# A change to a kernel

A Trainium2 kernel in raw Bass. Each change is traced through the code before it is run; then its result is given, and at the end why.

## The inputs

From the reference program:

~~~python
kernel_name = 'mk_audio_tower_d2_tok_aud1d256_r4_25022c'
~~~

The reference program's inputs, by name, type and shape:

~~~text
x: float32 [64, 8192]
L0_tok_w1: float32 [16, 2, 3]
L0_tok_b1: float32 [16]
L0_tok_g1: float32 [16]
L0_tok_be1: float32 [16]
L0_tok_m1: float32 [16]
L0_tok_v1: float32 [16]
L0_tok_w2: float32 [64, 16, 3]
L0_tok_b2: float32 [64]
L0_tok_g2: float32 [64]
L0_tok_be2: float32 [64]
L0_tok_m2: float32 [64]
L0_tok_v2: float32 [64]
L0_tok_wq: float32 [8, 64]
L0_tok_bq: float32 [8]
L0_tok_wk: float32 [8, 64]
L0_tok_bk: float32 [8]
L0_tok_wv: float32 [64, 64]
L0_tok_bv: float32 [64]
L0_tok_gamma: float32 []
L0_tok_w3: float32 [128, 64, 4]
L0_tok_b3: float32 [128]
L0_tok_g3: float32 [128]
L0_tok_be3: float32 [128]
L0_tok_m3: float32 [128]
L0_tok_v3: float32 [128]
L0_attn_norm1_g: float32 [64]
L0_attn_norm1_b: float32 [64]
L0_attn_Wq: float32 [64, 64]
L0_attn_Wkv: float32 [64, 64]
L0_attn_Wproj: float32 [64, 64]
L0_attn_bproj: float32 [64]
L0_attn_norm2_g: float32 [64]
L0_attn_norm2_b: float32 [64]
L0_attn_W1: float32 [256, 64]
L0_attn_b1: float32 [256]
L0_attn_W2: float32 [64, 256]
L0_attn_b2: float32 [64]
L0_ffn_gate_w: float32 [64, 16]
L0_ffn_gate_b: float32 [16]
L0_ffn_w1: float32 [16, 64, 128]
L0_ffn_b1: float32 [16, 128]
L0_ffn_w2: float32 [16, 128, 64]
L0_ffn_b2: float32 [16, 64]
L0_ffn_gamma: float32 [64]
L0_ffn_beta: float32 [64]
L1_attn_WQ: float32 [64, 512]
L1_attn_WK: float32 [64, 512]
L1_attn_WV: float32 [64, 512]
L1_attn_Wout: float32 [512, 64]
L1_attn_bout: float32 [64]
L1_ffn_router_w: float32 [32, 64]
L1_ffn_router_b: float32 [32]
L1_ffn_W1: float32 [32, 64, 16]
L1_ffn_b1: float32 [32, 16]
L1_ffn_W2: float32 [32, 16, 64]
L1_ffn_b2: float32 [32, 64]
~~~

## The kernel

This version passes the check below. Parts that the changes do not touch are left out, as marked.

~~~python
from contextlib import ExitStack
import concourse.bass as bass
from concourse import mybir
F32 = mybir.dt.float32
F32R = mybir.dt.float32r
BF16 = mybir.dt.bfloat16
U32 = mybir.dt.uint32
ACT = mybir.ActivationFunctionType
ALU = mybir.AluOpType
AX = mybir.AxisListType.X
P = 128
S = 64
C = 64
L = 4096
EPS = 1e-5
GS = 8
NG = S // GS
POOL1, POOL2 = 8, 4
L1 = L // POOL1
# ... lines 20 to 24 left out
EXPERTS1, F1 = 32, 16
HID1 = EXPERTS1 * F1
# ... lines 27 to 37 stand in the diff
COLS += [("gatew", EXPERTS0), ("gatebr", EXPERTS0), ("iota16", EXPERTS0), ("eb1", EXPERTS0),
         ("eb2", C), ("gamr", C), ("betr", C)]
COLS += [("wqT", HEADS * C), ("wkT", HEADS * P), ("wvT", HEADS * P), ("wout", HEADS * C), ("boutr", C)]
COLS += [("routw", EXPERTS1), ("routbr", EXPERTS1), ("iota32", EXPERTS1), ("fw1", HID1), ("fb1", 4),
         ("fw2", 4 * C), ("fb2", C), ("sel32", HID1), ("eye2", C)]
NCOL = sum(w for _, w in COLS)
AT = {}
for _n, _w in COLS:
    AT[_n] = (sum(w for _, w in COLS[:[n for n, _ in COLS].index(_n)]), _w)
class Step:
    def __init__(self, nc, ctx, m, name, per=1):
# ... lines 49 to 58 left out
    def at(self, r, k=None):
        return r * self.per + (self.start + (self.per if k is None else k))
def col(m, name, rows=slice(0, P)):
    a, w = AT[name]
    return m.cst[rows, a:a + w]
def settle(eng, m):
    eng.sem_inc(m.waited, 1)
class Memory:
    pass
def tokenizer(nc, ctx, m):
    def sb(name, shape, dt=F32):
        return m.mem.enter_context(nc.sbuf_tensor(name, shape, dt))
    def step(name, per=1):
# ... lines 72 to 88 stand in the diff
    row_max = sb("t_rmax", [P, GS])
    neg_max = sb("t_nmax", [P, GS])
# ... lines 91 to 117 stand in the diff
    scale_sb = step("scale_sb", 2)
    prob_sb = step("prob_sb")
    half_sb = step("half_sb")
    probT_ps = step("probT_ps")
    probT_sb = step("probT_sb")
    attn_ps = step("attn_ps")
    x3_sb = step("x3_sb")
    conv3_ps = step("conv3_ps")
    h_sb = step("h0_sb")
# ... lines 127 to 326 stand in the diff
            eng.wait_ge(half_sb.sem, half_sb.at(g - 1))
            eng.tensor_scalar(row_scale[:, :], rec[:, :], col(m, "gamma"), None, ALU.mult).then_inc(scale_sb.sem, 1)
            eng.wait_ge(scale_sb.sem, scale_sb.at(g))
            eng.wait_ge(probT_ps.sem, probT_ps.at(g - 1))
# ... lines 331 to 397 stand in the diff
        eng.bn_stats(m.stat[:, bass.ds(g * n + s, 1), :], h[:, bass.ds(g * n + s, 1), :]).then_inc(done, 1)
def norm(name, twice=False, after=None):
    def make(nc, ctx, m):
        diff, m2, dd, var, dev, tmp, mean, rstd, rstd2 = m.norm_tiles
        own = ctx.enter_context(nc.semaphore(f"{name}_parts"))
        var_sb = ctx.enter_context(nc.semaphore(f"{name}_var"))
        std_sb = ctx.enter_context(nc.semaphore(f"{name}_std"))
        ready = ctx.enter_context(nc.semaphore(f"{name}_ready"))
# ... lines 406 to 408 left out
        def dve(eng):
            eng.wait_ge(stat_sem, stat_value)
            st = m.stat
            eng.tensor_tensor(diff[:, :], st[:, :, 1], st[:, :, 4], ALU.subtract).then_inc(own, 1)
# ... lines 413 to 441 left out
    def __init__(self, nc, ctx, name, n, mem=None):
        self.hi, self.lo, self.f = ((mem or ctx).enter_context(nc.sbuf_tensor(f"{name}_{k}", [P, n], dt))
                                    for k, dt in (("hi", F32R), ("lo", F32R), ("f", F32)))
        self.sem = ctx.enter_context(nc.semaphore(name + "_split"))
    def make(self, eng, src, scale=None):
# ... lines 447 to 451 left out
def lagged(eng, n, ahead, rest, early=0):
    for g in range(1 + early):
        ahead(g, g % 2)
    rest(0, 0, 2, False)
    rest(1, 1, 2, True)
    with eng.Fori(1, n // 2 - 1) as i:
        rest(2 * i, 0, 2, True)
        rest(2 * i + 1, 1, 2, True)
    rest(n - 2, 0, 1, True)
    rest(n - 1, 1, 0, True)
    rest(n, 0, None, True)
class Turned:
    def __init__(self, nc, ctx, m, name, src, bank, keep=None):
        self.nc, self.m, self.src, self.bank, self.keep = nc, m, src, bank, keep
        sb = lambda n, s, dt=F32: m.mem.enter_context(nc.sbuf_tensor(f"{name}_{n}", s, dt))
# ... lines 467 to 472 left out
        def step(n, per=1):
            return Step(nc, ctx, m, f"{name}_{n}", per)
# ... lines 475 to 485 left out
        last, scale = self.xc[b][:, :, :], self.rstd
# ... lines 487 to 510 left out
    def dve(self, eng, g, b):
        eng.wait_ge(self.hi_sb.sem, self.hi_sb.at(g))
        eng.tensor_tensor(self.xs[b][64:P, :], self.m.ps[64:P, self.bank, :],
                          self.xs[b][64:P, :].bitcast(F32), ALU.subtract).then_inc(self.lo_sb.sem, 1)
def attention0(nc, ctx, m):
    def sb(name, shape, dt=F32):
        return m.mem.enter_context(nc.sbuf_tensor("a0_" + name, shape, dt))
    def step(name, per=1):
        return Step(nc, ctx, m, "a0_" + name, per)
    m.rounds = TG
    HD = C // HEADS
    SCALE = float(HD) ** -0.5
    T = Turned(nc, ctx, m, "a0", m.h, 0, keep=m.y)
# ... lines 524 to 526 left out
    tok = [sb(f"tok{b}", [P, TS, P]) for b in range(2)]
# ... lines 528 to 540 left out
    once = ctx.enter_context(nc.semaphore("a0_set_once"))
# ... lines 542 to 547 left out
    k_turn, k_sb = step("k_turn"), step("k_sb")
    q_turn, q_sb = step("q_turn"), step("q_sb")
# ... lines 550 to 552 left out
    attn_ps, attn_sb = step("attn_ps"), step("attn_sb")
    y_ps, x1_sb = step("y_ps"), step("x1_sb")
    x1_stat = step("x1_stat", TS)
    before = (m.h_last.sem, m.h_last.at(m.h_rounds))
    m.stat_last = (x1_stat.sem, x1_stat.at(TG - 1))
    def pool(eng):
        def ahead(g, b):
            T.pool(eng, g, b)
        def rest(g, b, left, back):
# ... lines 562 to 571 left out
            eng.tensor_copy(v0[b][:, :, 0:HD], tok[b][:, :, 0:HD]).then_inc(v0_sb.sem, 1)
# ... lines 573 to 576 left out
            eng.tensor_tensor(qs[:, :, :].rearrange("p s (h d) -> p (s h) d", d=HD),
                              qe[:, :, :].rearrange("p s (h d) -> p (s h) d", d=HD),
                              qrec[:, :].unsqueeze(2).broadcast_to([P, TS * HEADS, HD]),
                              ALU.mult).then_inc(q_soft.sem, 1)
            eng.wait_ge(local_rec.sem, local_rec.at(g))
            eng.wait_ge(p_turn.sem, p_turn.at(g - 1))
            eng.tensor_tensor(lprob[:, :, :], lex[:, :, :], lrec[:, :].unsqueeze(2).broadcast_to([P, TS, P]),
                              ALU.mult).then_inc(local_prob.sem, 1)
            eng.wait_ge(k_rec.sem, k_rec.at(g))
# ... lines 586 to 591 stand in the diff
        eng.memset(aT[C:C + 1, :], 1.0).then_inc(once, 1)
        eng.wait_ge(once, 3)
        eng.wait_ge(*T.norm)
        lagged(eng, TG, ahead, rest, early=1)
    def pe(eng):
# ... lines 597 to 610 left out
        def ahead(g, b):
            T.pe(eng, g, b)
            project(g, b)
# ... lines 614 to 621 left out
        def turn(g, b):
# ... lines 623 to 697 left out
        def ahead(g, b):
            T.dve(eng, g, b)
            tokens(g, b)
# ... lines 701 to 747 left out
        def count(g):
            eng.wait_ge(x1_sb.sem, x1_sb.at(g))
            stats(eng, m, m.y, g, TS, x1_stat.sem)
# ... lines 751 to 787 left out
        def ahead(g, b):
            T.act(eng, g, b, proj_ps)
            project(g, b)
# ... lines 791 to 835 left out
def mlp0(nc, ctx, m):
    def sb(name, shape, dt=F32):
        return m.mem.enter_context(nc.sbuf_tensor("m0_" + name, shape, dt))
    def step(name, per=1):
        return Step(nc, ctx, m, "m0_" + name, per)
    m.rounds = TG
    T = Turned(nc, ctx, m, "m0", m.y, 0)
    w1 = m.split["wm1"]
    hid = [[sb(f"hid{b}{n}", [P, NT]) for n in range(2)] for b in range(2)]
    bias = sb("bias", [P, 2])
# ... lines 846 to 849 left out
    out_ps, h_sb, h_stat = step("out_ps"), step("h_sb"), step("h_stat", TS)
    before = m.stat_last
    m.h_last, m.h_rounds, m.stat_last = h_sb, TG - 1, (h_stat.sem, h_stat.at(TG - 1))
    def pool(eng):
        def ahead(g, b):
            T.pool(eng, g, b)
            sl = bass.ds(g * TS, TS)
            settle(eng, m)
            eng.tensor_tensor(m.h[:, sl, :], m.h[:, sl, :], m.y[:, sl, :], ALU.add).then_inc(base_sb.sem, 1)
            eng.wait_ge(base_sb.sem, base_sb.at(g, 1))
            settle(eng, m)
            eng.tensor_tensor(m.h[:, sl, :], m.h[:, sl, :],
                              col(m, "bm2r").unsqueeze(1).broadcast_to([P, TS, C]), ALU.add).then_inc(base_sb.sem, 1)
# ... lines 863 to 883 left out
        def rest(g, b, left, back):
            if left is not None:
                hidden(g, b)
            if left:
                T.pe(eng, g + 1, 1 - b)
            if back:
                out(g - 1, 1 - b)
# ... lines 891 to 918 left out
        def rest(g, b, left, back):
            for c in range(0 if left is None else 2):
                eng.wait_ge(hid_ps.sem, hid_ps.at(g, c + 1))
                eng.wait_ge(out_ps.sem, out_ps.at(g - 2))
                nc.scalar.activation(hid[b][c][:, :], m.ps[:, 1 + c, :], ACT.Gelu,
                                     bias=bias[:, c:c + 1]).then_inc(hid_sb.sem, 1)
                if c == 0 and left:
                    T.act(eng, g + 1, 1 - b, hid_ps)
# ... lines 927 to 931 left out
    def sb(name, shape, dt=F32):
        return m.mem.enter_context(nc.sbuf_tensor("e0_" + name, shape, dt))
    def step(name, per=1):
        return Step(nc, ctx, m, "e0_" + name, per)
    m.rounds = TG
    E, RING = EXPERTS0, 3
    T = Turned(nc, ctx, m, "e0", m.h, 0)
    gate = m.split["gatew"]
    w1_hi, w1_lo = m.ew1_hi, m.ew1_lo
    w2 = m.ew2_sb
# ... lines 942 to 956 left out
    yc_sb, yn_sb, h_sb, h_stat = step("yc_sb"), step("yn_sb", 2), step("h_sb"), step("h_stat", TS)
# ... lines 958 to 961 left out
    before = m.stat_last
# ... lines 963 to 965 left out
    def rounds(eng, rest, ahead, finish=None):
# ... lines 967 to 1087 left out
        def ahead(g, b, k):
            if k in (0, None):
                T.dve(eng, g, b)
            if k in (1, None):
                choose(g)
            if k in (2, None):
                soften(g)
# ... lines 1095 to 1153 left out
        def soften(g):
            eng.wait_ge(gexp_sb.sem, gexp_sb.at(g))
            eng.tensor_scalar(den[:, :], gexp[:, :], 1.0, None, ALU.add).then_inc(soft_sb.sem, 1)
            eng.wait_ge(soft_sb.sem, soft_sb.at(g, 1))
            eng.reciprocal(g1[:, :], den[:, :]).then_inc(soft_sb.sem, 1)
            eng.wait_ge(soft_sb.sem, soft_sb.at(g, 2))
            eng.tensor_tensor(g2[:, :], gexp[:, :], g1[:, :], ALU.mult).then_inc(soft_sb.sem, 1)
# ... lines 1161 to 1189 left out
        def ahead(g, b, k):
            if k in (0, None):
                T.act(eng, g, b, hid_ps)
            if k in (1, None):
                eng.wait_ge(gap_sb.sem, gap_sb.at(g))
                eng.wait_ge(soft_sb.sem, soft_sb.at(g - 1))
                nc.scalar.activation(gexp[:, :], gap[:, :], ACT.Exp).then_inc(gexp_sb.sem, 1)
# ... lines 1197 to 1223 left out
    def sb(name, shape, dt=F32):
        return m.mem.enter_context(nc.sbuf_tensor("a1_" + name, shape, dt))
    def step(name, per=1):
        return Step(nc, ctx, m, "a1_" + name, per)
    m.rounds = TG
    H, V, W = HEADS, C + 1, 96
    T = Turned(nc, ctx, m, "a1", m.h, 0)
# ... lines 1231 to 1235 left out
    ex = [sb(f"ex{b}", [P, H, P]) for b in range(2)]
    prob = [sb(f"prob{b}", [P, H, P]) for b in range(2)]
# ... lines 1238 to 1244 left out
    score_ps, max_sb, diff_sb, exp_sb = step("score_ps", TS), step("max_sb", TS), step("diff_sb", TS), step("exp_sb", TS)
    turn_ps, prob_sb = step("turn_ps", TS), step("prob_sb", TS)
    sum_ps, rec_sb, part_sb = step("sum_ps", TS), step("rec_sb", TS), step("part_sb", TS)
    add_sb, h_sb, h_stat = step("add_sb", 3 * TS), step("h_sb", TS), step("h_stat", TS)
    before = m.stat_last
    m.h_last, m.h_rounds, m.stat_last = h_sb, TG - 1, (h_stat.sem, h_stat.at(TG - 1))
    weights = ((w_a, m.ps[:, 2, :], float(C / H) ** -0.5), (w_m, m.ps[:, 3, :], 1.0))
    def rounds(eng, order, turned, piece=None, early=0, prepare=None, **parts):
# ... lines 1253 to 1255 left out
        for n, at in enumerate(places):
            slots[at] = (lambda g, b, n=n: piece(g, b, n)) if piece else None
        def rest(g, b, first=False, more=True):
# ... lines 1259 to 1275 left out
        rest(0, 0, first=True)
# ... lines 1277 to 1439 left out
        for w, src, scale in weights:
# ... lines 1441 to 1444 left out
def experts1(nc, ctx, m):
    def sb(name, shape, dt=F32):
        return m.mem.enter_context(nc.sbuf_tensor("e1_" + name, shape, dt))
    def step(name, per=1):
        return Step(nc, ctx, m, "e1_" + name, per)
    m.rounds = TG
    E, NC = EXPERTS1, HID1 // P
    T = Turned(nc, ctx, m, "e1", m.h, 0)
    rout, w1 = m.split["routw"], m.split["fw1"]
# ... lines 1454 to 1460 left out
    sel_sb, zeros = (ctx.enter_context(nc.semaphore("e1_" + n)) for n in ("sel", "zeros"))
# ... lines 1462 to 1465 left out
    half_ps, half_sb, out_ps, res_sb = step("half_ps"), step("half_sb"), step("out_ps"), step("res_sb")
# ... lines 1467 to 1539 left out
        def ahead(g, b):
            T.pe(eng, g, b)
            eng.wait_ge(rout.sem, 3)
            eng.wait_ge(w1.sem, 3)
            eng.wait_ge(sel_sb, 1)
            eng.wait_ge(zeros, 3)
# ... lines 1546 to 1577 left out
        def rest(g, b, left, back):
            if left is not None:
                choose(g, b)
            if left:
                T.dve(eng, g + 1, 1 - b)
            if left is not None:
                turned_hot(g, b)
            if back:
                result(g - 1, 1 - b)
# ... lines 1587 to 1592 left out
    def act(eng):
        def rest(g, b, left, back):
            if back:
                for c in range(NC):
# ... lines 1597 to 1599 left out
                    nc.scalar.activation(hid[c][:, :], m.ps[:, 2 + c, :], ACT.Relu,
                                         bias=m.cst[:, AT["fb1"][0] + c:AT["fb1"][0] + c + 1]).then_inc(hid_sb.sem, 1)
# ... lines 1602 to 1607 left out
            if left is not None:
# ... lines 1609 to 1612 left out
                nc.scalar.activation(hotT[b][0:E, :], m.ps[0:E, 1, :], ACT.Identity).then_inc(hotT_sb.sem, 1)
# ... lines 1614 to 1618 left out
def audio_tower_kernel(nc, x, cst, ew1, ew2, out):
    with ExitStack() as ctx:
        m = Memory()
        m.x, m.ended, m.raised, m.ahead_of_stores = x, [], [], []
        m.cst = ctx.enter_context(nc.sbuf_tensor("cst", [P, NCOL], F32))
        m.h = ctx.enter_context(nc.sbuf_tensor("h", [P, S, C], F32))
        m.y = ctx.enter_context(nc.sbuf_tensor("y", [P, S, C], F32))
        m.stat = ctx.enter_context(nc.sbuf_tensor("stat", [P, S, 6], F32))
# ... lines 1627 to 1632 stand in the diff
        m.dve_pre = ctx.enter_context(nc.semaphore("dve_pre"))
        m.out, m.ew1, m.ew2 = out, ew1, ew2
        m.norm_tiles = [ctx.enter_context(nc.sbuf_tensor(f"norm_{n}", [P, S], F32)) for n in
                        ("diff", "m2", "dd", "var", "dev", "tmp", "mean", "rstd", "rstd2")]
        m.split = {n: Split(nc, ctx, n, AT[n][1]) for n in ("wkv2", "wq2", "wtok", "wm1", "gatew", "routw", "fw1")}
        m.ew1_hi = ctx.enter_context(nc.sbuf_tensor("ew1_hi", [P, EXPERTS0 * F0], F32R))
        m.ew1_lo = ctx.enter_context(nc.sbuf_tensor("ew1_lo", [P, EXPERTS0 * F0], F32R))
        m.ew1_f = ctx.enter_context(nc.sbuf_tensor("ew1_f", [P, EXPERTS0 * F0], F32))
# ... lines 1641 to 1651 stand in the diff
                m.steps = []
                phases.append(make(nc, ctx, m))
            m.ended += m.steps
# ... lines 1655 to 1661 stand in the diff
                eng.sem_inc(sem, 16)
# ... lines 1663 to 1666 left out
        def _(eng):
            eng.memset(m.ew2_sb[:, EXPERTS0 * C:], 0.0).then_inc(m.ew2_pad, 1)
            eng.memset(m.eps[:, :], EPS).then_inc(m.eps_sem, 1)
# ... lines 1670 to 1673 left out
        def _(eng):
# ... lines 1675 to 1678 left out
        def _(eng):
# ... lines 1680 to 1683 left out
        def _(eng):
# ... lines 1685 to 1689 left out
def constants(i):
    import numpy as np
    c = np.zeros((P, NCOL), np.float32)
    def put(name, a, row=0):
        at, w = AT[name]
        a = np.asarray(a)
        a = a.reshape(a.shape[0], -1)
        c[row:row + a.shape[0], at:at + a.shape[1]] = a
    def rows(name, v):
        put(name, np.broadcast_to(np.asarray(v).reshape(1, -1), (P, np.asarray(v).size)))
    def tok(n):
        return np.asarray(i["L0_tok_" + n])
    put("ident", np.eye(P, dtype=np.float32))
    rows("g1r", np.tile(tok("g1"), 8)), rows("v1r", np.tile(tok("v1"), 8))
    rows("g2r", np.tile(tok("g2"), 2)), rows("v2r", np.tile(tok("v2"), 2))
    for n, reps in ((1, 8), (2, 2), (3, 1)):
        for k in ("b", "m", "g", "be", "v"):
            put(f"{k}{n}", np.tile(tok(f"{k}{n}"), reps)[:, None])
    w1, w2, w3 = (tok(n) for n in ("w1", "w2", "w3"))
# ... lines 1709 to 1735 stand in the diff
    import numpy as np
# ... lines 1737 to 1739 left out
    x = np.asarray(inputs["x"]).reshape(S, 2, L)
    ew1, ew2 = expert_layout(inputs)
    arrays = {"x_dram": np.pad(x, ((0, 0), (0, 0), (1, 1))), "cst_dram": constants(inputs),
# ... lines 1743 to 1748 left out
def more_constants(i, put, rows):
# ... lines 1750 to 1762 left out
    wq, wkv = a0("Wq").T, a0("Wkv").T
# ... lines 1764 to 1792 left out
    w1 = np.asarray(i["L0_ffn_w1"]).transpose(1, 0, 2).reshape(C, EXPERTS0 * F0)
    return np.concatenate([w1, w1]), np.asarray(i["L0_ffn_w2"]).transpose(1, 0, 2).reshape(F0, EXPERTS0 * C)
~~~

## The check

Each version is built for the chip and then run in the instruction-level simulator with its race detector on. The run must end, and the outputs must be finite and agree with the reference within bounds. A version can fail by a data race, a semaphore race, a deadlock, NaN or inf, wrong values, a read of memory that it has not written, or a refusal by the build. The simulator fills memory that was never written with NaN and refuses most reads of bytes that still belong to an earlier tile. The race detector takes semaphore waits and drains, with what follows from them, as order. Queue order serves between TensorE's matmuls and transposes, except in the row-tile case below; on another engine it does not order a compute instruction's write after an earlier compute instruction's read, whatever the distance. It also counts as data races, when nothing orders them, two engines on one PSUM bank and 32-partition quadrant, reads included; two matmuls from different row tiles of one tiling mode into one bank and quadrant; and two Pool instructions in which different Q7 cores both read or both write the same 16 partitions, the cores being counted from each operand's start partition. A wait on an engine's compute instruction covers its earlier compute instructions. Most reads of SBUF or PSUM bytes last written under another tensor's name are refused, padding included.

## Change 1, to the kernel above

~~~diff
--- before.py
+++ after.py
@@ -27,11 +27,11 @@
 MLP = 256
 SHUT = 2.0 ** 100
 HALVES = (slice(0, P // 2), slice(P // 2, P))
-COLS = [("ident", P)]
-COLS += [("g1r", P), ("v1r", P), ("w1", P), ("g2r", P), ("v2r", P), ("w2", P)]
+COLS = [("g1r", P), ("v1r", P), ("w1", P), ("g2r", P), ("v2r", P)]
 COLS += [(n + str(i), 1) for i in (1, 2, 3) for n in ("b", "m", "g", "be", "v")]
-COLS += [("gamma", 1), ("wq0", P), ("wq1", P), ("wk", P), ("bq0", 1), ("bq1", 1), ("bk", 1),
-         ("wv", P), ("bvr", P), ("w3", 8 * P)]
+COLS += [("gamma", 1), ("bv", 1), ("bq", 1), ("bk", 1)]
+TOK_A = sum(w for _, w in COLS)
+COLS += [("ident", P), ("w2", 3 * P), ("wq", P), ("wk", P), ("wv", P), ("w3", 4 * P)]
 TOK_END = sum(w for _, w in COLS)
 COLS += [("n1g", 1), ("n1b", 1), ("wkv2", P), ("wq2", P), ("wtok", P), ("wproj", C), ("headmask", C),
          ("n2g", 1), ("n2b", 1), ("wm1", MLP), ("bm1", 2), ("wm2", 2 * C), ("bm2r", C)]
@@ -72,17 +72,17 @@
         return Step(nc, ctx, m, name, per)
     m.rounds = NG
     NP = GS // 2
-    PAIRS = (1, 2, 3, 0)
-    TAPS = ((1, 0, L1 - 1), (0, 0, L1), (0, 1, L1 - 1))
-    K2 = 96
-    x_in = [sb(f"x_in{b}", [K2, L]) for b in range(2)]
+    H2 = L // 2
+    Q = L1 // 8
+    K1 = 48
+    x_in = [sb(f"x_in{b}", [64 + K1, H2]) for b in range(2)]
     c1_max = [sb(f"c1_max{b}", [P, L1]) for b in range(2)]
-    c2_in = [sb(f"c2_in{b}", [K2, NP, L1]) for b in range(2)]
+    c1 = [sb(f"c1{b}", [P, L1 + 2]) for b in range(2)]
     c2_max = sb("c2_max", [P, NP * P])
-    x2 = sb("x2", [P, NP * P])
+    x2 = [sb(f"x2{b}", [P, NP * P]) for b in range(2)]
     x3 = sb("x3", [P, NP, P + 2])
-    qk = sb("qk", [P, 3, NP * P])
-    v_tok = sb("v_tok", [P, NP, P])
+    q_sb, k_sb = sb("t_q", [P, NP * P]), sb("t_k", [P, NP * P])
+    v_tok = [sb(f"v_tok{b}", [P, NP, P]) for b in range(2)]
     ex = sb("t_ex", [P, GS, P])
     prob = sb("t_prob", [P, GS, P])
     probT = sb("t_probT", [P, GS, P])
@@ -91,27 +91,25 @@
     row_sum = sb("t_rsum", [P, GS])
     rec = sb("t_rec", [P, GS])
     row_scale = sb("t_rscale", [P, GS])
-    w1s, w2s = sb("w1s", [P, P]), sb("w2s", [P, P])
+    w1s, w2s = sb("w1s", [P, P]), sb("w2s", [P, 3, P])
     r1, r2 = sb("r1", [P, P]), sb("r2", [P, P])
     rr = sb("rr", [P, 3])
     sc = sb("sc", [P, 3])
     bi = sb("bi", [P, 3])
+    gbv = sb("gbv", [P, 1])
     x_sem = [ctx.enter_context(nc.semaphore(f"x_loaded{b}")) for b in range(2)]
-    x_pad = [ctx.enter_context(nc.semaphore(f"x_padded{b}")) for b in range(2)]
-    c2_pad = ctx.enter_context(nc.semaphore("c2_padded"))
+    padded = ctx.enter_context(nc.semaphore("edges_zeroed"))
     std = ctx.enter_context(nc.semaphore("norm_std"))
     prep = ctx.enter_context(nc.semaphore("norm_folded"))
+    w2_sb = ctx.enter_context(nc.semaphore("w2_folded"))
     conv1_ps = step("conv1_ps", 4)
     conv1_max = step("conv1_max", 4)
-    pooled1 = step("pooled1", 3 * (NP - 1))
-    pooled1_last = step("pooled1_last", 3)
-    conv2_ps = step("conv2_ps", NP)
-    conv2_max = step("conv2_max", NP)
+    pooled1 = step("pooled1")
+    conv2_ps = step("conv2_ps")
+    conv2_max = step("conv2_max", 2)
     pooled2 = step("pooled2")
-    qkv_ps = step("qkv_ps", 4)
-    qk_sb = step("qk_sb", 2)
-    k_sb = step("t_k_sb")
-    v_sb = step("v_sb")
+    qkv_ps = step("qkv_ps", 3)
+    qkv_sb = step("qkv_sb", 3)
     energy_ps = step("energy_ps")
     negmax = step("negmax", 2)
     exp_sb = step("exp_sb", GS)
@@ -127,200 +125,186 @@
     h_stat = step("h0_stat", GS)
     m.stat_last = (h_stat.sem, h_stat.at(NG - 1))
     m.h_last, m.h_rounds = h_sb, NG - 1
+    m.attended = (x3_sb.sem, x3_sb.at(NG - 1))
+    def second(g):
+        return not isinstance(g, int) or g >= 2
     def sp(eng):
         def load(g, b, j):
             if j is not None:
                 eng.wait_ge(conv1_ps.sem, conv1_ps.at(g - 2))
-            for k in range(3):
-                if k == 2 and j is None:
-                    eng.wait_ge(x_pad[b], 2)
-                rows = m.x[bass.ds(g * GS, GS), :, k:k + L].rearrange("s c l -> (s c) l")
-                eng.dma_start(x_in[b][16 * k:16 * k + 16, :], rows).then_inc(x_sem[b], 16)
+            for r in range(2):
+                for k in range(3):
+                    rows = m.x[bass.ds(g * GS, GS), :, r * H2 + k:r * H2 + k + H2].rearrange("s c l -> (s c) l")
+                    a = 64 * r + 16 * k
+                    eng.dma_start(x_in[b][a:a + 16, :], rows).then_inc(x_sem[b], 16)
         load(0, 0, None)
+        m.load_rest(eng)
         load(1, 1, None)
         m.load_layers(eng)
         with eng.Fori(1, NG // 2) as i:
             load(2 * i, 0, i)
             load(2 * i + 1, 1, i)
     def pool(eng):
-        eng.wait_ge(m.eps_sem, 1)
         for b in range(2):
-            if b:
-                eng.wait_ge(x_pad[0], 2)
-            eng.memset(x_in[b][32:64, :], 0.0).then_inc(x_pad[b], 1)
-        eng.wait_ge(x_pad[1], 2)
-        for b in range(2):
-            if b:
-                eng.wait_ge(c2_pad, 2)
-            eng.memset(c2_in[b][0:32, :, 0:1], 0.0).then_inc(c2_pad, 1)
-            eng.wait_ge(c2_pad, 2 * b + 1)
-            eng.memset(c2_in[b][64:96, :, L1 - 1:L1], 0.0).then_inc(c2_pad, 1)
-        eng.wait_ge(c2_pad, 4)
-        eng.memset(x3[:, :, 0:1], 0.0).then_inc(c2_pad, 1)
-        eng.memset(x3[:, :, P + 1:P + 2], 0.0).then_inc(c2_pad, 1)
-        eng.wait_ge(c2_pad, 6)
-        def relu1(g, b):
-            p, q = NP - 1, 32 * (NP - 1)
-            eng.wait_ge(conv1_max.sem, conv1_max.at(g))
-            eng.wait_ge(conv2_ps.sem, conv2_ps.at(g - 2))
-            eng.wait_ge(half_sb.sem, half_sb.at(g - 2))
-            for k, (to, of, n) in enumerate(TAPS):
-                settle(eng, m)
-                eng.tensor_scalar(c2_in[b][32 * k:32 * k + 32, p, to:to + n], c1_max[b][q:q + 32, of:of + n],
-                                  bi[q:q + 32, 0:1], 0.0, ALU.add, ALU.max).then_inc(pooled1_last.sem, 1)
-                eng.wait_ge(pooled1_last.sem, pooled1_last.at(g, k + 1))
+            eng.memset(c1[b][:, 0:1], 0.0).then_inc(padded, 1)
+            eng.memset(c1[b][:, L1 + 1:L1 + 2], 0.0).then_inc(padded, 1)
+        eng.memset(x3[:, :, 0:1], 0.0).then_inc(padded, 1)
+        eng.memset(x3[:, :, P + 1:P + 2], 0.0).then_inc(padded, 1)
         def rest(g, b, left, back):
-            if left is None:
-                return
-            half = slice(GS // 2, GS)
-            if left:
-                relu1(g + 1, 1 - b)
-            eng.wait_ge(scale_sb.sem, scale_sb.at(g))
-            eng.wait_ge(probT_ps.sem, probT_ps.at(g - 1))
-            eng.tensor_tensor(prob[:, half, :], ex[:, half, :], row_scale[:, half].unsqueeze(2).broadcast_to([P, GS // 2, P]),
-                              ALU.mult).then_inc(half_sb.sem, 1)
-        eng.wait_ge(prep, 6)
-        lagged(eng, NG, relu1, rest)
+            if back:
+                half = slice(GS // 2, GS)
+                eng.wait_ge(scale_sb.sem, scale_sb.at(g - 1))
+                eng.wait_ge(probT_ps.sem, probT_ps.at(g - 2))
+                eng.tensor_tensor(prob[:, half, :], ex[:, half, :],
+                                  row_scale[:, half].unsqueeze(2).broadcast_to([P, GS // 2, P]),
+                                  ALU.mult).then_inc(half_sb.sem, 1)
+        lagged(eng, NG, lambda g, b: None, rest)
     def pe(eng):
         def conv1(g, b, h):
             if h == 0:
-                eng.wait_ge(x_sem[b], (g - b) * 24 + 48)
-            if h < 2:
-                eng.wait_ge(conv1_max.sem, conv1_max.at(g - 1, h + 3))
+                eng.wait_ge(x_sem[b], (g - b) * 48 + 96)
+                eng.wait_ge(conv1_max.sem, conv1_max.at(g - 1))
+                if not isinstance(g, int) or g >= 4:
+                    eng.wait_ge(h_sb.sem, h_sb.at(g - 4))
             else:
-                eng.wait_ge(conv1_max.sem, conv1_max.at(g, h - 1))
-            for t in range(2):
-                mm = eng.matmul(m.ps[:, 2 * (h % 2) + t, :], w1s[0:K2, :],
-                                x_in[b][:, (2 * h + t) * 512:(2 * h + t + 1) * 512],
+                eng.wait_ge(conv1_max.sem, conv1_max.at(g, h))
+            for r in range(2):
+                rows = slice(64 * r, 64 * r + K1)
+                mm = eng.matmul(m.ps[:, r, :], w1s[rows, :], x_in[b][rows, h * 512:(h + 1) * 512],
                                 start=True, stop=True)
             mm.then_inc(conv1_ps.sem, 1)
-        def conv3(g):
+        def conv2(g, b):
+            eng.wait_ge(pooled1.sem, pooled1.at(g))
+            eng.wait_ge(qkv_sb.sem, qkv_sb.at(g - 1))
+            for k in range(3):
+                for p in range(NP):
+                    rows = slice(32 * p, 32 * p + 32)
+                    mm = eng.matmul(m.ps[:, 2 + p, :], w2s[rows, k, :], c1[b][rows, k:k + L1],
+                                    start=(k == 0), stop=(k == 2))
+            mm.then_inc(conv2_ps.sem, 1)
+        def conv3(g, before):
             eng.wait_ge(x3_sb.sem, x3_sb.at(g))
-            eng.wait_ge(h_sb.sem, h_sb.at(g - 1))
-            for s in range(2):
-                for k in range(4):
-                    a = AT["w3"][0] + (4 * s + k) * P
-                    mm = eng.matmul(m.ps[:, 5, s * 256:(s + 1) * 256], m.cst[:, a:a + P],
-                                    x3[:, :, k:k + P - 1:2], start=(k == 0), stop=(k == 3))
+            eng.wait_ge(conv1_max.sem, conv1_max.at(before))
+            a = AT["w3"][0]
+            for k in range(4):
+                for r, rows in enumerate(HALVES):
+                    mm = eng.matmul(m.ps[:, r, 0:256], m.cst[rows, a + k * P:a + (k + 1) * P],
+                                    x3[rows, :, k:k + P - 1:2], start=(k == 0), stop=(k == 3))
             mm.then_inc(conv3_ps.sem, 1)
-        def rest(g, b, left, back):
-            if left is None:
-                conv3(g - 1)
-                return
-            eng.wait_ge(h_sb.sem, h_sb.at(g - 2))
-            for p in PAIRS:
-                if p == 0:
-                    eng.wait_ge(x3_sb.sem, x3_sb.at(g - 1))
-                if p < NP - 1:
-                    eng.wait_ge(pooled1.sem, pooled1.at(g, 3 * p + 3))
-                else:
-                    eng.wait_ge(pooled1_last.sem, pooled1_last.at(g))
-                eng.matmul(m.ps[:, 4 + p, :], w2s[0:K2, :], c2_in[b][:, p, :],
-                           start=True, stop=True).then_inc(conv2_ps.sem, 1)
-            if left > 1:
-                conv1(g + 2, b, 0)
+        def qkv(g, b):
             eng.wait_ge(pooled2.sem, pooled2.at(g))
-            for n, w in ((2, "wk"), (0, "wq0"), (1, "wq1")):
-                eng.matmul(m.ps[:, 4 + n, :], col(m, w), x2[:, :], start=True, stop=True).then_inc(qkv_ps.sem, 1)
+            for n, w in enumerate(("wk", "wq")):
+                eng.matmul(m.ps[:, 2 + n, :], col(m, w), x2[b][:, :], start=True, stop=True).then_inc(qkv_ps.sem, 1)
             for p in range(NP):
-                mm = eng.matmul(m.ps[:, 7, p * P:(p + 1) * P], x2[:, p * P:(p + 1) * P],
+                mm = eng.matmul(m.ps[:, 4, p * P:(p + 1) * P], x2[b][:, p * P:(p + 1) * P],
                                 col(m, "wv"), start=True, stop=True)
             mm.then_inc(qkv_ps.sem, 1)
-            eng.wait_ge(qk_sb.sem, qk_sb.at(g))
-            eng.wait_ge(k_sb.sem, k_sb.at(g))
-            for s in range(GS):
-                p = s // 2
-                mm = eng.matmul(m.ps[:, 4 + s // 4, (s % 4) * P:(s % 4 + 1) * P],
-                                qk[:, s % 2, p * P:(p + 1) * P], qk[:, 2, p * P:(p + 1) * P],
-                                start=True, stop=True)
+        def energy(g, b):
+            eng.wait_ge(qkv_sb.sem, qkv_sb.at(g, 2))
+            eng.wait_ge(x3_sb.sem, x3_sb.at(g - 1))
+            for p in range(NP):
+                for r, rows in enumerate(HALVES):
+                    mm = eng.matmul(m.ps[:, 6 + r, p * P:(p + 1) * P], q_sb[rows, p * P:(p + 1) * P],
+                                    k_sb[rows, p * P:(p + 1) * P], start=True, stop=True)
             mm.then_inc(energy_ps.sem, 1)
-            if left > 1:
-                for h in range(1, 4):
-                    conv1(g + 2, b, h)
-            eng.wait_ge(v_sb.sem, v_sb.at(g))
+        def turn(g):
             for half, ready in enumerate((prob_sb, half_sb)):
                 eng.wait_ge(ready.sem, ready.at(g))
-                for s in range(4 * half, 4 * half + 4):
-                    mm = eng.transpose(m.ps[:, 6 + half, (s % 4) * P:(s % 4 + 1) * P], prob[:, s, :],
+                for i in range(4 * half, 4 * half + 4):
+                    mm = eng.transpose(m.ps[:, 6 + half, (i % 4) * P:(i % 4 + 1) * P], prob[:, i, :],
                                        col(m, "ident"))
             mm.then_inc(probT_ps.sem, 1)
-            if back:
-                conv3(g - 1)
+        def attend(g, b):
             eng.wait_ge(probT_sb.sem, probT_sb.at(g))
-            for s in range(GS):
-                r = 64 * (s % 2)
-                mm = eng.matmul(m.ps[r:r + 64, 4, (s // 2) * P:(s // 2 + 1) * P],
-                                v_tok[:, s // 2, r:r + 64], probT[:, s, :], start=True, stop=True)
+            for p in range(NP):
+                for r, rows in enumerate(HALVES):
+                    mm = eng.matmul(m.ps[rows, 6, p * P:(p + 1) * P], v_tok[b][:, p, rows], probT[:, 4 * r + p, :],
+                                    start=True, stop=True)
             mm.then_inc(attn_ps.sem, 1)
+        def rest(g, b, left, back):
+            more = (left or 0) > 1
+            if left is not None:
+                conv2(g, b)
+            if second(g):
+                conv3(g - 2, min(g + 1, NG - 1) if isinstance(g, int) else g + 1)
+            if more:
+                conv1(g + 2, b, 0)
+            if left is not None:
+                qkv(g, b)
+            if more:
+                conv1(g + 2, b, 1)
+            if back:
+                turn(g - 1)
+            if more:
+                conv1(g + 2, b, 2)
+            if back:
+                attend(g - 1, 1 - b)
+            if more:
+                conv1(g + 2, b, 3)
+            if left is not None:
+                energy(g, b)
+        def ahead(g, b):
+            for h in range(4):
+                conv1(g, b, h)
+        eng.wait_ge(prep, 5)
+        ahead(0, 0)
+        eng.wait_ge(w2_sb, 1)
+        eng.wait_ge(padded, 6)
+        eng.wait_ge(m.cstb_sem, 16)
+        ahead(1, 1)
+        lagged(eng, NG, lambda g, b: None, rest)
+        conv3(NG - 1, NG - 1)
+    def dve(eng):
         eng.wait_ge(m.cst_sem, 16)
-        eng.wait_ge(prep, 6)
-        for pad in x_pad:
-            eng.wait_ge(pad, 2)
-        eng.wait_ge(c2_pad, 6)
-        lagged(eng, NG, lambda g, b: [conv1(g, b, h) for h in range(4)], rest, early=1)
-    def dve(eng):
-        for b in range(2):
-            eng.memset(x_in[b][64:K2, :], 0.0).then_inc(x_pad[b], 1)
-        eng.wait_ge(m.cst_sem, 16)
-        eng.wait_ge(std, 3)
+        for n in range(3):
+            eng.tensor_tensor(bi[:, n:n + 1], col(m, f"b{n + 1}"), col(m, f"m{n + 1}"), ALU.subtract).then_inc(m.dve_pre, 1)
+        eng.tensor_tensor(gbv[:, :], col(m, "gamma"), col(m, "bv"), ALU.mult).then_inc(m.dve_pre, 1)
+        eng.wait_ge(std, 2)
         eng.reciprocal(r1[:, :], r1[:, :]).then_inc(m.dve_pre, 1)
-        eng.reciprocal(r2[:, :], r2[:, :]).then_inc(m.dve_pre, 1)
         eng.reciprocal(rr[:, :], rr[:, :]).then_inc(m.dve_pre, 1)
-        eng.wait_ge(m.dve_pre, 3)
+        eng.wait_ge(m.dve_pre, 6)
         eng.tensor_tensor(r1[:, :], r1[:, :], col(m, "g1r"), ALU.mult).then_inc(m.dve_pre, 1)
-        eng.tensor_tensor(r2[:, :], r2[:, :], col(m, "g2r"), ALU.mult).then_inc(m.dve_pre, 1)
         for n in range(3):
             eng.tensor_tensor(sc[:, n:n + 1], rr[:, n:n + 1], col(m, f"g{n + 1}"), ALU.mult).then_inc(m.dve_pre, 1)
-            eng.tensor_tensor(bi[:, n:n + 1], col(m, f"b{n + 1}"), col(m, f"m{n + 1}"), ALU.subtract).then_inc(m.dve_pre, 1)
-        eng.wait_ge(m.dve_pre, 11)
+        eng.wait_ge(m.dve_pre, 10)
         eng.tensor_tensor(w1s[:, :], r1[:, :], col(m, "w1"), ALU.mult).then_inc(prep, 1)
-        eng.tensor_tensor(w2s[:, :], r2[:, :], col(m, "w2"), ALU.mult).then_inc(prep, 1)
         eng.tensor_tensor(bi[:, :], bi[:, :], sc[:, :], ALU.mult).then_inc(prep, 1)
-        eng.wait_ge(prep, 3)
+        eng.wait_ge(prep, 2)
         for n in range(3):
             eng.tensor_tensor(bi[:, n:n + 1], bi[:, n:n + 1], col(m, f"be{n + 1}"), ALU.add).then_inc(prep, 1)
+        eng.wait_ge(std, 3)
+        eng.reciprocal(r2[:, :], r2[:, :]).then_inc(m.dve_pre, 1)
+        eng.wait_ge(m.dve_pre, 11)
+        eng.tensor_tensor(r2[:, :], r2[:, :], col(m, "g2r"), ALU.mult).then_inc(m.dve_pre, 1)
+        def fold_w2():
+            eng.wait_ge(m.cstb_sem, 16)
+            eng.wait_ge(m.dve_pre, 12)
+            eng.tensor_tensor(w2s[:, :, :], r2[:, :].unsqueeze(1).broadcast_to([P, 3, P]),
+                              col(m, "w2").rearrange("p (k n) -> p k n", k=3), ALU.mult).then_inc(w2_sb, 1)
         def reduce1(g, b, h):
             eng.wait_ge(conv1_ps.sem, conv1_ps.at(g, h + 1))
             if h == 0:
                 eng.wait_ge(pooled1.sem, pooled1.at(g - 2))
-                eng.wait_ge(pooled1_last.sem, pooled1_last.at(g - 2))
-            src = m.ps[:, 2 * (h % 2):2 * (h % 2) + 2, :].rearrange("p a (l k) -> p (a l) k", k=POOL1)
-            eng.tensor_reduce(c1_max[b][:, h * P:(h + 1) * P], src, AX, ALU.max).then_inc(conv1_max.sem, 1)
+            src = m.ps[:, 0:2, :].rearrange("p a (l k) -> p a l k", k=POOL1)
+            to = c1_max[b][:, :].rearrange("p (a q) -> p a q", a=2)[:, :, h * Q:(h + 1) * Q]
+            eng.tensor_reduce(to, src, AX, ALU.max).then_inc(conv1_max.sem, 1)
         def count(g, half):
             eng.wait_ge(h_sb.sem, h_sb.at(g))
             stats(eng, m, m.h, g, GS, h_stat.sem, (GS // 2 * half, GS // 2 * (half + 1)))
-        def rest(g, b, left, back):
-            if left is None:
-                count(g - 2, 1)
-                count(g - 1, 0)
-                count(g - 1, 1)
-                return
-            for n, p in enumerate(PAIRS):
-                eng.wait_ge(conv2_ps.sem, conv2_ps.at(g, n + 1))
-                if n == 0:
-                    eng.wait_ge(pooled2.sem, pooled2.at(g - 1))
-                src = m.ps[:, 4 + p, :].rearrange("p (l k) -> p l k", k=POOL2)
-                eng.tensor_reduce(c2_max[:, p * P:(p + 1) * P], src, AX, ALU.max).then_inc(conv2_max.sem, 1)
-            if left > 1:
-                reduce1(g + 2, b, 0)
-            if not isinstance(g, int) or g >= 2:
-                count(g - 2, 1)
-            eng.wait_ge(qkv_ps.sem, qkv_ps.at(g, 1))
-            eng.wait_ge(energy_ps.sem, energy_ps.at(g - 1))
-            eng.tensor_scalar(qk[:, 2, :], m.ps[:, 6, :], col(m, "bk"), None, ALU.add).then_inc(k_sb.sem, 1)
-            eng.wait_ge(qkv_ps.sem, qkv_ps.at(g))
-            eng.tensor_tensor(v_tok[:, :, :], m.ps[:, 7, :].rearrange("p (n c) -> p n c", n=NP),
-                              col(m, "bvr").unsqueeze(1).broadcast_to([P, NP, P]),
-                              ALU.add).then_inc(v_sb.sem, 1)
+        def maxima(g):
             eng.wait_ge(energy_ps.sem, energy_ps.at(g))
-            eng.tensor_reduce(row_max[:, :], m.ps[:, 4:6, :].rearrange("p a (s j) -> p (a s) j", j=P), AX,
+            eng.tensor_reduce(row_max[:, :], m.ps[:, 6:8, :].rearrange("p a (s j) -> p (a s) j", j=P), AX,
                               ALU.max).then_inc(negmax.sem, 1)
             eng.wait_ge(negmax.sem, negmax.at(g, 1))
             eng.wait_ge(exp_sb.sem, exp_sb.at(g - 1))
             eng.tensor_scalar(neg_max[:, :], row_max[:, :], -1.0, None, ALU.mult).then_inc(negmax.sem, 1)
-            if left > 1:
-                reduce1(g + 2, b, 1)
-                reduce1(g + 2, b, 2)
+        def reduce2(g):
+            eng.wait_ge(conv2_ps.sem, conv2_ps.at(g))
+            eng.wait_ge(pooled2.sem, pooled2.at(g - 1))
+            for n in range(2):
+                src = m.ps[:, 2 + 2 * n:4 + 2 * n, :].rearrange("p a (l k) -> p (a l) k", k=POOL2)
+                eng.tensor_reduce(c2_max[:, 2 * n * P:2 * (n + 1) * P], src, AX, ALU.max).then_inc(conv2_max.sem, 1)
+        def soften(g):
             eng.wait_ge(exp_sb.sem, exp_sb.at(g))
             eng.reciprocal(rec[:, :], row_sum[:, :]).then_inc(scale_sb.sem, 1)
             eng.wait_ge(scale_sb.sem, scale_sb.at(g, 1))
@@ -331,67 +315,102 @@
             eng.tensor_tensor(prob[:, 0:GS // 2, :], ex[:, 0:GS // 2, :],
                               row_scale[:, 0:GS // 2].unsqueeze(2).broadcast_to([P, GS // 2, P]),
                               ALU.mult).then_inc(prob_sb.sem, 1)
-            if left > 1:
-                reduce1(g + 2, b, 3)
+        def add(g, b):
             eng.wait_ge(attn_ps.sem, attn_ps.at(g))
             eng.wait_ge(conv3_ps.sem, conv3_ps.at(g - 1))
-            eng.tensor_tensor(x3[:, :, 1:P + 1], m.ps[:, 4, :].rearrange("p (n l) -> p n l", n=NP),
-                              x2[:, :].rearrange("p (n l) -> p n l", n=NP), ALU.add).then_inc(x3_sb.sem, 1)
-            if back:
-                count(g - 1, 0)
-        eng.wait_ge(c2_pad, 6)
-        lagged(eng, NG, lambda g, b: [reduce1(g, b, h) for h in range(4)], rest, early=1)
+            eng.scalar_tensor_tensor(out=x3[:, :, 1:P + 1], in0=m.ps[:, 6, :].rearrange("p (n l) -> p n l", n=NP),
+                                     scalar=gbv[:, 0:1], in1=x2[b][:, :].rearrange("p (n l) -> p n l", n=NP),
+                                     op0=ALU.add, op1=ALU.add).then_inc(x3_sb.sem, 1)
+        def rest(g, b, left, back):
+            more = (left or 0) > 1
+            if back:
+                maxima(g - 1)
+            if left is not None:
+                reduce2(g)
+            if more:
+                reduce1(g + 2, b, 0)
+            if second(g):
+                count(g - 2, 0)
+            if back:
+                soften(g - 1)
+            if more:
+                reduce1(g + 2, b, 1)
+            if second(g):
+                count(g - 2, 1)
+            if more:
+                reduce1(g + 2, b, 2)
+            if back:
+                add(g - 1, 1 - b)
+            if more:
+                reduce1(g + 2, b, 3)
+        for h in range(4):
+            reduce1(0, 0, h)
+        fold_w2()
+        for h in range(4):
+            reduce1(1, 1, h)
+        eng.wait_ge(padded, 6)
+        lagged(eng, NG, lambda g, b: None, rest)
+        count(NG - 1, 0)
+        count(NG - 1, 1)
     def act(eng):
-        nc.scalar.activation(r1[:, :], col(m, "v1r"), ACT.Sqrt, bias=m.eps[:, :]).then_inc(std, 1)
-        nc.scalar.activation(r2[:, :], col(m, "v2r"), ACT.Sqrt, bias=m.eps[:, :]).then_inc(std, 1)
         a = AT["v1"][0]
         d = AT["v2"][0] - a
+        nc.scalar.activation(r1[:, :], col(m, "v1r"), ACT.Sqrt, bias=m.eps[:, :]).then_inc(std, 1)
         nc.scalar.activation(rr[:, :], m.cst[:, a:a + 2 * d + 1:d], ACT.Sqrt, bias=m.eps[:, :]).then_inc(std, 1)
+        nc.scalar.activation(r2[:, :], col(m, "v2r"), ACT.Sqrt, bias=m.eps[:, :]).then_inc(std, 1)
         eng.preload_act_table(ACT.Exp)
-        def relu1(g, b, p):
-            if p == 0:
-                eng.wait_ge(conv1_max.sem, conv1_max.at(g))
-                eng.wait_ge(conv2_ps.sem, conv2_ps.at(g - 2))
-            q = 32 * p
-            for k, (to, of, n) in enumerate(TAPS):
-                nc.scalar.activation(c2_in[b][32 * k:32 * k + 32, p, to:to + n],
-                                     c1_max[b][q:q + 32, of:of + n], ACT.Relu,
-                                     bias=bi[q:q + 32, 0:1]).then_inc(pooled1.sem, 1)
+        def relu1(g, b):
+            eng.wait_ge(conv1_max.sem, conv1_max.at(g))
+            eng.wait_ge(conv2_ps.sem, conv2_ps.at(g - 2))
+            nc.scalar.activation(c1[b][:, 1:L1 + 1], c1_max[b][:, :], ACT.Relu, bias=bi[:, 0:1]).then_inc(pooled1.sem, 1)
+        def last(g):
+            eng.wait_ge(conv3_ps.sem, conv3_ps.at(g))
+            nc.scalar.activation(m.h[:, bass.ds(g * GS, GS), :].rearrange("q (p s) l -> q s p l", s=2),
+                                 m.ps[:, 0:2, 0:256].rearrange("q s (p l) -> q s p l", p=NP), ACT.Identity,
+                                 bias=bi[:, 2:3], scale=sc[:, 2:3]).then_inc(h_sb.sem, 1)
+        def exps(g, some):
+            if some[0] == 0:
+                eng.wait_ge(negmax.sem, negmax.at(g))
+                eng.wait_ge(prob_sb.sem, prob_sb.at(g - 1))
+                eng.wait_ge(half_sb.sem, half_sb.at(g - 1))
+            for i in some:
+                nc.scalar.activation(ex[:, i, :], m.ps[:, 6 + i // 4, (i % 4) * P:(i % 4 + 1) * P], ACT.Exp,
+                                     bias=neg_max[:, i:i + 1], accum_out=row_sum[:, i:i + 1]).then_inc(exp_sb.sem, 1)
         def rest(g, b, left, back):
-            def more(p):
-                if left:
-                    relu1(g + 1, 1 - b, p)
-            def last(g):
-                eng.wait_ge(conv3_ps.sem, conv3_ps.at(g))
-                nc.scalar.activation(m.h[:, bass.ds(g * GS, GS), :].rearrange("q (p s) l -> q s p l", s=2),
-                                     m.ps[:, 5, :].rearrange("q (s p l) -> q s p l", s=2, p=NP), ACT.Identity,
-                                     bias=bi[:, 2:3], scale=sc[:, 2:3]).then_inc(h_sb.sem, 1)
-            if left is None:
-                last(g - 1)
-                return
-            eng.wait_ge(conv2_max.sem, conv2_max.at(g))
-            eng.wait_ge(x3_sb.sem, x3_sb.at(g - 1))
-            nc.scalar.activation(x2[:, :], c2_max[:, :], ACT.Relu, bias=bi[:, 1:2]).then_inc(pooled2.sem, 1)
-            more(0)
-            for n, w in enumerate(("bq0", "bq1")):
-                eng.wait_ge(qkv_ps.sem, qkv_ps.at(g, n + 2))
-                nc.scalar.activation(qk[:, n, :], m.ps[:, 4 + n, :], ACT.Identity, bias=col(m, w)).then_inc(qk_sb.sem, 1)
-            eng.wait_ge(negmax.sem, negmax.at(g))
-            eng.wait_ge(prob_sb.sem, prob_sb.at(g - 1))
-            eng.wait_ge(half_sb.sem, half_sb.at(g - 1))
-            for s in range(GS):
-                nc.scalar.activation(ex[:, s, :], m.ps[:, 4 + s // 4, (s % 4) * P:(s % 4 + 1) * P], ACT.Exp,
-                                     bias=neg_max[:, s:s + 1], accum_out=row_sum[:, s:s + 1]).then_inc(exp_sb.sem, 1)
-            more(1)
-            eng.wait_ge(probT_ps.sem, probT_ps.at(g))
-            nc.scalar.activation(probT[:, :, :], m.ps[:, 6:8, :].rearrange("p a (s j) -> p (a s) j", j=P),
-                                 ACT.Identity).then_inc(probT_sb.sem, 1)
-            more(2)
-            if back:
-                last(g - 1)
-        eng.wait_ge(prep, 6)
-        eng.wait_ge(c2_pad, 6)
-        lagged(eng, NG, lambda g, b: [relu1(g, b, p) for p in range(NP - 1)], rest)
+            if back:
+                exps(g - 1, (0, 1, 2))
+            if second(g):
+                last(g - 2)
+            if back:
+                exps(g - 1, (3, 4, 5))
+            if left is not None:
+                eng.wait_ge(conv2_max.sem, conv2_max.at(g))
+                eng.wait_ge(x3_sb.sem, x3_sb.at(g - 2))
+                nc.scalar.activation(x2[b][:, :], c2_max[:, :], ACT.Relu, bias=bi[:, 1:2]).then_inc(pooled2.sem, 1)
+            if back:
+                exps(g - 1, (6, 7))
+            if left is not None:
+                eng.wait_ge(energy_ps.sem, energy_ps.at(g - 1))
+                for n, (to, bias) in enumerate(((k_sb, "bk"), (q_sb, "bq"))):
+                    eng.wait_ge(qkv_ps.sem, qkv_ps.at(g, n + 1))
+                    nc.scalar.activation(to[:, :], m.ps[:, 2 + n, :], ACT.Identity,
+                                         bias=col(m, bias)).then_inc(qkv_sb.sem, 1)
+                eng.wait_ge(qkv_ps.sem, qkv_ps.at(g))
+                eng.wait_ge(attn_ps.sem, attn_ps.at(g - 2))
+                nc.scalar.activation(v_tok[b][:, :, :].rearrange("p n c -> p (n c)"), m.ps[:, 4, :],
+                                     ACT.Identity).then_inc(qkv_sb.sem, 1)
+            if left:
+                relu1(g + 1, 1 - b)
+            if back:
+                eng.wait_ge(probT_ps.sem, probT_ps.at(g - 1))
+                eng.wait_ge(attn_ps.sem, attn_ps.at(g - 2))
+                nc.scalar.activation(probT[:, :, :], m.ps[:, 6:8, :].rearrange("p a (s j) -> p (a s) j", j=P),
+                                     ACT.Identity).then_inc(probT_sb.sem, 1)
+        eng.wait_ge(prep, 5)
+        eng.wait_ge(padded, 6)
+        relu1(0, 0)
+        lagged(eng, NG, lambda g, b: None, rest)
+        last(NG - 1)
     return dict(sp=sp, pool=pool, pe=pe, dve=dve, act=act)
 def stats(eng, m, h, g, n, done, some=None):
     for s in range(*(some or (n,))):
@@ -586,6 +605,7 @@
             eng.wait_ge(ctx_sb.sem, ctx_sb.at(g - 1))
             eng.tensor_tensor(mask[:, :, :], col(m, "headmask", slice(0, C)).unsqueeze(1).broadcast_to([C, TS, C]),
                               krec[:, :].unsqueeze(2).broadcast_to([C, TS, C]), ALU.mult).then_inc(mask_sb.sem, 1)
+        eng.wait_ge(*m.attended)
         for b in range(2):
             eng.memset(v0[b][:, :, :], 0.0).then_inc(once, 1)
         eng.wait_ge(once, 2)
@@ -1627,6 +1647,7 @@
         m.eps = ctx.enter_context(nc.sbuf_tensor("eps", [P, 1], F32))
         m.ps = ctx.enter_context(nc.psum_tensor("ps", [P, 8, 512], F32))
         m.cst_sem = ctx.enter_context(nc.semaphore("constants_loaded"))
+        m.cstb_sem = ctx.enter_context(nc.semaphore("tokenizer_constants_loaded"))
         m.cst2_sem = ctx.enter_context(nc.semaphore("layer_constants_loaded"))
         m.eps_sem = ctx.enter_context(nc.semaphore("eps_set"))
         m.waited = ctx.enter_context(nc.semaphore("waits_alone"))
@@ -1641,11 +1662,13 @@
         m.ew2_sb = ctx.enter_context(nc.sbuf_tensor("ew2_sb", [P, EXPERTS0 * C + C], F32))
         m.ew1_sem, m.ew2_sem, m.ew2_pad, m.ew_split = (
             ctx.enter_context(nc.semaphore(n)) for n in ("ew1_loaded", "ew2_loaded", "ew2_padded", "ew1_split"))
+        def load_rest(eng):
+            eng.dma_start(m.cst[:, TOK_A:TOK_END], cst[:, TOK_A:TOK_END]).then_inc(m.cstb_sem, 16)
         def load_layers(eng):
             eng.dma_start(m.cst[:, TOK_END:NCOL], cst[:, TOK_END:NCOL]).then_inc(m.cst2_sem, 16)
             eng.dma_start(m.ew1_f[:, :], ew1).then_inc(m.ew1_sem, 16)
             eng.dma_start(m.ew2_sb[:, 0:EXPERTS0 * C], ew2).then_inc(m.ew2_sem, 16)
-        m.load_layers = load_layers
+        m.load_rest, m.load_layers = load_rest, load_layers
         phases = []
         for make in PHASES:
             with ExitStack() as m.mem:
@@ -1655,7 +1678,7 @@
         block = ctx.enter_context(nc.Block())
         @block.sync
         def _(eng):
-            eng.dma_start(m.cst[:, 0:TOK_END], cst[:, 0:TOK_END]).then_inc(m.cst_sem, 16)
+            eng.dma_start(m.cst[:, 0:TOK_A], cst[:, 0:TOK_A]).then_inc(m.cst_sem, 16)
             for step in m.raised:
                 eng.sem_inc(step.sem, step.start)
             for sem in m.ahead_of_stores:
@@ -1709,27 +1732,21 @@
     a = np.zeros((3, 8, 2, 8, 16), np.float32)
     for s in range(8):
         a[:, s, :, s, :] = w1.transpose(2, 1, 0)
-    put("w1", a.reshape(48, P))
-    a = np.zeros((3, 2, 16, 2, 64), np.float32)
+    put("w1", a.reshape(48, P)), put("w1", a.reshape(48, P), 64)
+    a = np.zeros((4, 2, 16, 3, 2, 64), np.float32)
     for s in range(2):
-        a[:, s, :, s, :] = w2.transpose(2, 1, 0)
-    put("w2", a.reshape(96, P))
+        a[:, s, :, :, s, :] = w2.transpose(1, 2, 0)
+    put("w2", a.reshape(P, 3 * P))
     put("gamma", np.broadcast_to(tok("gamma"), (P, 1)))
+    put("bv", np.tile(tok("bv"), 2)[:, None])
+    q, k, v = np.zeros((3, 2, 64, 2, 64), np.float32)
     for s in range(2):
-        put(f"wq{s}", np.pad(tok("wq").T, ((0, 0), (64 * s, 56 - 64 * s + 64))), 64 * s)
-        put(f"bq{s}", tok("bq")[:, None], 64 * s)
+        q[s, :, s, :8], k[s, :, s, :8], v[s, :, s, :] = tok("wq").T, tok("wk").T, tok("wv").T
+        put("bq", tok("bq")[:, None], 64 * s)
         put("bk", tok("bk")[:, None], 64 * s)
-    a = np.zeros((2, 64, 2, 64), np.float32)
-    b = np.zeros((2, 64, 2, 64), np.float32)
+    put("wq", q.reshape(P, P)), put("wk", k.reshape(P, P)), put("wv", v.reshape(P, P))
     for s in range(2):
-        a[s, :, s, :8] = tok("wk").T
-        b[s, :, s, :] = tok("wv").T
-    put("wk", a.reshape(P, P)), put("wv", b.reshape(P, P))
-    rows("bvr", np.tile(tok("bv"), 2))
-    a = np.zeros((2, 64, 2, 4, P), np.float32)
-    for s in range(2):
-        a[s, :, s] = w3.transpose(1, 2, 0)
-    put("w3", a.reshape(P, 8 * P))
+        put("w3", w3.transpose(1, 2, 0), 64 * s)
     more_constants(i, put, rows)
     return c
 def kernel(**inputs):
~~~

### Trace

1. The hunks in order.
 - COLS: region A (`g1r` to `bk`) and region B (`ident`, `w2`, `wq`, `wk`, `wv`, `w3`), divided at `TOK_A`.
 - Tiles: `x_in` becomes two row halves, `c1` replaces `c2_in`, `x2` and `v_tok` are doubled, `gbv` is new.
 - Semaphores: `padded`, `w2_sb`, new step sizes.
 - sp: six loads per round. Pool: only pads and half of `prob`.
 - pe: conv1 and conv3 on banks 0-1, conv2 on 2-5, qkv on 2-4, energy, turn and attend on 6-7.
 - dve and act: reordered with one or two rounds of lag.
 - attention0 pool: waits on `m.attended`.
 - Main: `cstb_sem`, `load_rest`. Host: new weight layouts.

2. Loads. Six DMAs of 16 make 96 per round per buffer. `(g - b) * 48 + 96` gives 96 for g=0 and 1, 192 for g=2, 384 for g=6. Load g waits `conv1_ps.at(g - 2)`, so no later round can fill an earlier count. The furthest index is 2048+2+2048 = 4098, the padded length. Partitions 0-47 and 64-111 are written and exactly those are read.

3. Do the preliminary counts hold? Three `bi`, one `gbv`, two reciprocals make `dve_pre` 6; `r1` and three `sc` make 10; the `r2` pair make 11 and 12. `prep` is 1+1+3 = 5, matching PE and ACT. `std` 2 covers `r1` and `rr` in ACT's order, and 3 covers `r2`. `fold_w2` waits `cstb_sem` and 12. `v1` to `v2` is still five columns. `padded` gets 4+2 = 6. Those waits close it.

4. Loop ends. With NG=8, `lagged` runs rest(0), rest(1), the loop for g=2 to 5, then 6, 7, 8. relu1 runs 0, then 1 to 7. conv1 runs 0, 1, then 2 to 7. conv3, `last` and `count` run 0 to 6, then 7 after the loop. exps, soften, turn, attend and add run 0 to 7. Every step gets eight rounds.

5. Banks 0 and 1. At g=2, conv3(0) waits `conv1_max.at(3)`; conv1(4) then waits `h_sb.at(0)`, which frees the conv3 result. At g=6 no conv1 follows conv3(4). Can conv3(5) at g=7 overwrite what `last(4)` reads? conv2(7) precedes it and waits `qkv_sb.at(6)`; ACT issues `last(4)` before those activations in rest(6). A wait on an ACT instruction covers earlier ones, so this closes. conv3(6) follows energy(7), which waits `qkv_sb.at(7, 2)`, behind `last(5)`. conv3(7) follows attend(7), which waits `probT_sb.at(7)`, behind `last(6)`.

6. Banks 2 to 5. conv2(g) waits `qkv_sb.at(g-1)`: ACT has read 2, 3 and 4. Bank 5's reader is `reduce2(g-1)`, covered through `conv2_max`, then `pooled2`, which qkv waited. qkv(g) waits `pooled2.at(g)`, so DVE has finished all four banks. ACT reads bank 2 after count 1 while PE writes bank 3: different banks.

7. Banks 6 and 7. energy(g) waits `x3_sb.at(g-1)`, so add's read of bank 6 is over; attend(g-1) waited `probT_sb`, so bank 7 is free. turn waits `prob_sb`, which follows all eight exps. attend waits ACT's read of both banks. No two engines meet on a bank.

8. Row tiles. The Trainium skill (PSUM) says different row tiles may not write one bank together. conv1 and conv3 send half r to bank r, energy to 6+r, conv2 tile p to bank 2+p. attend contracts over 128 rows and splits by columns. Start rows 0, 32, 64 and 96 are listed legal by the TensorE page. Interleaved accumulations have separate banks, so no `first_mm` clears another group.

9. SBUF reuse. `c1_max[b]` waits `pooled1.at(g-2)`; `c1[b]` waits `conv2_ps.at(g-2)`; `c2_max` waits `pooled2.at(g-1)`; `x2[b]` waits `x3_sb.at(g-2)`, past both qkv and add. `q_sb` and `k_sb` wait `energy_ps.at(g-1)`. `v_tok[b]` and `probT` wait `attn_ps`. `ex` waits both prob halves. `row_max` is rewritten after `energy_ps.at(g)`, which rests on add(g-1), later than its reader. `rec` is rewritten after `exp_sb.at(g)`, which rests on `prob_sb.at(g-1)`. `x3` waits `conv3_ps.at(g-1)`. All closed.

10. Can round g=2 stall? PE: conv2(2) has pooled1(2) from ACT's rest(1); conv3(0) has x3(0) and conv1_max(3) from DVE's rest(1). DVE: maxima(1), reduce2(2), reduce1(4,0). ACT: exps(1), last(0), pooled2(2), exps 6 and 7. soften(1) then runs, so turn(1) runs; ACT finishes qkv_sb(2), relu1(3), probT_sb(1); attend(1), then add(1), then energy(2). conv1(4,3) needs only reduce1(4,2), placed before add. No cycle. Negative rounds reach at(-2), as the earlier version's waits did; `at(g - 4)` is guarded to g>=4 or the symbolic loop, where it starts at round 0. The code computing `start` is left out.

11. Values. conv1 puts outputs h*512 on of each half into banks 0 and 1; `[:, :, h*Q:(h+1)*Q]` with Q=64 places both. w2 rows are 32p+16s+c, matching conv1's column order. q, k and v are block-diagonal by sample. Energy slot 4r+p is matched in attend. Weight rows of softmax sum to one, scaled by gamma, so dropping `bv` from v and adding gamma*bv in `scalar_tensor_tensor` is the same algebra. That operation has one PSUM tensor and SBUF operands starting at partition 0. w3's 4*128 columns on both halves match conv3, and `last` unpacks s from the bank and p from the column.

12. Region B readers: DVE and PE wait `cstb_sem`. ACT's `bk` and `bq` lie in region A. The dropped pool wait on `eps_sem` ordered only pool's own memsets of separate tiles. The pad memsets all start at partition 0, so their cores match.

13. Memory reused by attention0. Pool's `v0` and `aT` memsets come before `T.norm`. `m.attended` = x3_sb(7) covers all tokenizer accesses to its phase tiles except conv3(7)'s read of `x3` and ACT's last reads of `bi` and `sc`. Would `v0` or `aT` lie over those? `x3` is about 30,800 to 32,900 bytes into the tokenizer's tiles; the sizes ahead of `v0` are left out, so no overlap can be shown. DVE's and ACT's own final work already follows conv3(7). Total space shrinks.

14. Nothing printed leads to a failure. The riskiest new access is conv3(5)'s write over banks 0-1 after `last(4)`, closed by `eng.wait_ge(qkv_sb.sem, qkv_sb.at(g - 1))` in conv2. The residue is a possible race at the phase change. A pass is expected.

Verdict before the run: it passes the check (chance of passing: 77 in 100).

### Result

The version passed the check. It also gave the right result on a Trainium2 chip.

## Why change 1 passed

A near version failed with a data race:

~~~text
RaceCondition: Single-core race (core 0)
WRITE(a0_v00) without proper synchronization with prior op READ(t_ex) which is DVE instruction #165, but this WRITE is only synchronized with DVE instructions through #164.
Prior Instruction I-6112 : DVE TensorTensor wait:S[probT_ps]>=9 out=[dt.float32@t_prob_set:[[1024, 128], [1, 512]]] in=[dt.float32@t_ex_set:[[1024, 128], [1, 512]], dt.float32@t_rscale_set:[[8, 128], [1, 4], [0, 128]]] op=AluOpType.mult  update:S[prob_sb]++1
Current Instruction I-280 :  PL Memset out=[dt.float32@a0_v00_set:[[256, 128], [1, 256]]] mode=Const constant=0  update:S[a0_set_once]++1
~~~

From that version to this one:

~~~diff
--- before.py
+++ after.py
@@ -126,4 +126,5 @@
     m.stat_last = (h_stat.sem, h_stat.at(NG - 1))
     m.h_last, m.h_rounds = h_sb, NG - 1
+    m.attended = (x3_sb.sem, x3_sb.at(NG - 1))
     def second(g):
         return not isinstance(g, int) or g >= 2
@@ -605,4 +606,5 @@
             eng.tensor_tensor(mask[:, :, :], col(m, "headmask", slice(0, C)).unsqueeze(1).broadcast_to([C, TS, C]),
                               krec[:, :].unsqueeze(2).broadcast_to([C, TS, C]), ALU.mult).then_inc(mask_sb.sem, 1)
+        eng.wait_ge(*m.attended)
         for b in range(2):
             eng.memset(v0[b][:, :, :], 0.0).then_inc(once, 1)
~~~

The easiest place to break is the phase change, where attention0's tiles take over bytes that the tokenizer's tiles used. Pool writes `v0` and `aT` before it waits `T.norm`. Its own last tokenizer work waits `scale_sb.at(g - 1)`, that is round 7, and covers DVE only up to `row_scale`. The next DVE instruction, which reads `ex` to fill the first half of `prob`, stays outside that wait.

The near version's message names this pair: I-6112 reads `t_ex` and raises `prob_sb`, I-280 clears `a0_v00`, and Pool is ordered with DVE through #164 only, one short of #165. The wait `probT_ps>=9` fits round 7 if `start` is 2 (that line is left out).

The two versions differ only in `m.attended = (x3_sb.sem, x3_sb.at(NG - 1))` and `eng.wait_ge(*m.attended)` ahead of the memsets. `add(7)` is later on DVE than I-6112, so a wait on it covers that read. It also rests on `attn_ps`, and through it on `probT_sb`, the transposes, `half_sb` and the exponentials.

The deciding rule comes from the check: a wait on an engine's compute instruction covers its earlier compute instructions, and unordered accesses to reused bytes, one of them a write, are a race.

The trace in hindsight. The forecast was right, and step 13 decided it. It picked the clears before `T.norm` and the new wait as the risky crossing. 

Step 13's offsets recount: the sizes ahead of `x3` sum to 16384 + 4096 + 4112 + 2048 + 4096 = 30736, and its own 2080 makes 32816, so it lies at about those offsets. Going on, `ex` spans about 41,100 to 45,200. The message puts `a0_v00`, 1024 bytes per partition, over `t_ex`, hence clear of `x3`. The place of `aT` stays unprinted; the pass settles that no flagged race arises there.

Step 13 left the layout open because the sizes are left out, and step 10 left `start` open; the pass removes both doubts. Step 14 names the bank 0-1 reuse as riskiest, which is sound but is not where the near version failed.

To carry over. When a phase's tiles reuse an earlier phase's bytes and its first writes come before any phase-wide wait, check that the writing engine's waits and drains cover every final access there, reads and writes, and off TensorE its own too. A wait on the instruction just before the last reader is one short.
